# A change to a kernel

A Trainium2 kernel in raw Bass. Each change is traced through the code before it is run; then its result is given, and at the end why.

## The inputs

From the reference program:

~~~python
kernel_name = 'mk_xattn_seq_d2_seqx_r8_09b8d9'
~~~

The reference program's inputs, by name, type and shape:

~~~text
x: float32 [16, 128, 256]
ctx_2048: float32 [16, 128, 256]
L0_xattn_Wq: float32 [128, 128]
L0_xattn_Wk: float32 [128, 128]
L0_xattn_Wv: float32 [128, 128]
L0_xattn_Wo: float32 [128, 128]
L0_xattn_ln_q_g: float32 [128]
L0_xattn_ln_q_b: float32 [128]
L0_xattn_ln_kv_g: float32 [128]
L0_xattn_ln_kv_b: float32 [128]
L0_xattn_ffn_ln_g: float32 [128]
L0_xattn_ffn_ln_b: float32 [128]
L0_xattn_W1: float32 [128, 256]
L0_xattn_b1: float32 [256]
L0_xattn_W2: float32 [256, 128]
L0_xattn_b2: float32 [128]
L1_xattn_ln1_w: float32 [256]
L1_xattn_ln1_b: float32 [256]
L1_xattn_ln2_w: float32 [256]
L1_xattn_ln2_b: float32 [256]
L1_xattn_maa_x: float32 [256]
L1_xattn_maa_w1: float32 [256, 160]
L1_xattn_maa_w2: float32 [5, 32, 256]
L1_xattn_maa_stack: float32 [1, 5, 256]
L1_xattn_time_decay: float32 [256]
L1_xattn_td_w1: float32 [256, 64]
L1_xattn_td_w2: float32 [64, 256]
L1_xattn_u: float32 [32, 8, 1]
L1_xattn_Wr: float32 [256, 256]
L1_xattn_Wk: float32 [256, 256]
L1_xattn_Wv: float32 [256, 256]
L1_xattn_Wg: float32 [256, 256]
L1_xattn_Wo: float32 [256, 256]
L1_xattn_gn_w: float32 [256]
L1_xattn_gn_b: float32 [256]
L1_xattn_ffn_maa_k: float32 [256]
L1_xattn_ffn_maa_r: float32 [256]
L1_xattn_Wfk: float32 [256, 256]
L1_xattn_Wfr: float32 [256, 256]
L1_xattn_Wfv: float32 [256, 256]
~~~

## The kernel

This version passes the check below. Parts that the changes do not touch are left out, as marked.

~~~python
import math
import struct
import numpy as np
import concourse.bass as bass
from concourse import mybir
from contextlib import ExitStack
from dataclasses import dataclass
F32 = mybir.dt.float32
BF16 = mybir.dt.bfloat16
ACT = mybir.ActivationFunctionType
ALU = mybir.AluOpType
AX_X = mybir.AxisListType.X
# ... lines 13 to 33 left out
        self.slot = n % SLOTS
        self.use = n // SLOTS
# ... lines 36 to 39 left out
def attention(nc, env):
    sb, pb, sem, W = env["sb"], env["pb"], env["sem"], env["in"]
# ... lines 42 to 100 left out
    def tensor(pe, guests):
        def run(p):
            for s in range(UNITS):
# ... lines 104 to 115 left out
                for a in range(2):
                    if b:
                        qb, tp, hh = unit(s)
                        rows = slice(64 * hh, 64 * hh + ROWS)
# ... lines 120 to 123 left out
                    if cur:
                        kb, tp, hh = cunit(u)
                        rows = slice(64 * hh, 64 * hh + EROWS)
# ... lines 127 to 320 left out
    def sync(sp, guests):
        def run(p):
# ... lines 323 to 325 left out
            if l:
# ... lines 327 to 330 left out
                for w in range(2):
                    view = scr["stack"][l.slot, w].rearrange("(hh t d) m q -> hh (d m) t q", hh=2, d=D0)
                    for hh in range(2):
                        rows = slice(64 * hh, 64 * hh + ROWS)
# ... lines 335 to 397 left out
        self.slot = c % 2
        self.use = it + c // 2
def feed_forward(nc, env):
    sb, pb, sem, W, scr = env["sb"], env["pb"], env["sem"], env["in"], env["dram"]
    ident, half, epst = env["ident"], env["half"], env["epst"]
    wo, w1, w2, fvec = env["f_wo"], env["f_w1"], env["f_w2"], env["f_vec"]
    keep = env["keep"]
    den = env["den"]
    ctx_t = [keep(f"f_ctx{s}", [128, FP, T], F32) for s in range(2)]
    rden = [keep(f"f_rden{s}", [128, FP, T], F32) for s in range(2)]
    q_t = [keep(f"f_q{s}", [128, FP, T], F32) for s in range(2)]
# ... lines 409 to 428 left out
    def plan(v):
        def pair(off):
            return Pair(0, v + off) if 0 <= v + off < NPAIR else None
        return pair(1), pair(0), pair(-1), pair(-2)
# ... lines 433 to 567 left out
                dve.wait_ge(f_tok, a.n + 1)
                for j in range(4):
                    last = nc.vector.bn_stats(stats[:, j, :], t1[:, j, :])
                last.then_inc(f_stats, 1)
                dve.wait_ge(f_stats, a.n + 1)
                need(dve, f_rstd, a.n)
                need(dve, f_normed, a.n)
                nc.vector.tensor_copy(first[:, :], stats[:, 3, 0:1])
                for j in range(4):
                    last = nc.vector.bn_aggr(mv[:, j, :], stats[:, j, :])
                last.then_inc(f_aggr, 1)
            if c:
                dve.wait_ge(f_ff, c.n + 1)
                dve.wait_ge(f_rk, c.n + 1)
                need(dve, f_kept[c.slot], c.use * 16)
                nc.vector.tensor_tensor(o[c.slot][:, :, :].rearrange("p b q -> p (b q)"), O[:, :], rk[c.slot][:, :], ALU.add).then_inc(f_out, 1)
            if a:
                need(dve, f_out, a.n - 1)
                dve.wait_ge(f_r, a.n + 1)
                nc.vector.tensor_scalar(rk[a.slot][:, :], r[a.slot][:, :], fvec[:, 2:3], None, ALU.add).then_inc(f_rk, 1)
                dve.wait_ge(f_rstd, a.n + 1)
                need(dve, f_chan, a.n)
                for j in range(4):
                    last = nc.vector.tensor_scalar(xn[:, j, :], t1[:, j, :], mv[:, j, 0:1], rstd[:, j:j + 1], ALU.subtract, ALU.mult)
                last.then_inc(f_normed, 1)
        iterations(dve, run, {3: [lambda: invert(dve, NDEN - 1)], **then})
    return {"tensor": tensor, "scalar": scalar, "vector": vector, "gpsimd": gpsimd, "sync": sync,
            "load_denominators": load_denominators, "store_reciprocals": store_reciprocals, "load": load, "invert": invert, "kept": kept}
L1, E1, H1, S1 = 128, 256, 32, 8
EB = E1 // 128
GB = 2
NG = NB // GB
NMIX, DM, DD = 5, 32, 64
JH = 4
VECS = ("ln1_w", "ln1_b", "maa_x", "stack0", "stack1", "stack2", "stack3", "stack4", "time_decay", "u", "gn_w", "gn_b",
        "ln2_w", "ln2_b", "ffn_maa_k", "ffn_maa_r")
MIX_K, MIX_W, MIX_V, MIX_R, MIX_G = range(NMIX)
MIX_ORDER = (MIX_W, MIX_K, MIX_V, MIX_R, MIX_G)
def early_tiles(keep):
    N = GB * L1
    x_in = [keep(f"g_xin{i}", [128, GB, E1], F32) for i in range(2)]
# ... lines 609 to 615 stand in the diff
    sb, pb, sem, W, scr = env["sb"], env["pb"], env["sem"], env["in"], env["dram"]
    ident, half, epst = env["ident"], env["half"], env["epst"]
    w, vec, hvec = env["g_w"], env["g_vec"], env["g_hvec"]
    maa1, maa2, maa2b, td1, td2 = env["g_maa1"], env["g_maa2"], env["g_maa2b"], env["g_td1"], env["g_td2"]
    maa1x, headsum_u = env["g_maa1x"], env["g_headsum_u"]
    headsum, centre, headmean, hsel = env["g_headsum"], env["g_centre"], env["g_headmean"], env["g_hsel"]
    N = GB * L1
    def v(name, eb):
        return vec[:, eb, VECS.index(name):VECS.index(name) + 1]
    def t3(name):
        return sb(name, [128, EB, N], F32)
    def two(name):
        return [t3(f"{name}{i}") for i in range(2)]
    def bl(ap):
        return ap.rearrange("p (b l) -> p b l", b=GB)
    def cols(tile):
        return tile[:, :, :].rearrange("p a n -> p (a n)")
    x_in, st1, xn, sx, xa, th5, th5b, norms = env["early_tiles"]
# ... lines 634 to 640 stand in the diff
    UN = [(hb, jq) for jq in range(S1 // JH) for hb in range(EB)]
    NU = len(UN)
    vbc = [sb(f"g_vbc{i}", [128, JH, N], F32) for i in range(NU)]
    aS = [sb(f"g_a{i}", [128, JH, N], F32) for i in range(2)]
    SS = [sb(f"g_S{i}", [128, JH, N], F32) for i in range(2)]
    gth, ruk = t3("g_gth"), t3("g_ruk")
    gs, og = two("g_gs"), two("g_og")
    xres = [sb(f"g_xres{i}", [128, GB, E1], F32) for i in range(2)]
    st0 = [sb(f"g_st0_{i}", [128, EB, GB], F32) for i in range(2)]
    cent, sq, on, gated = t3("g_cent"), t3("g_sq"), t3("g_on"), t3("g_gated")
    sd, rg = sb("g_sd", [GB * H1, L1], F32), sb("g_rg", [GB * H1, L1], F32)
    x1 = sb("g_x1", [128, GB, E1], F32)
    xn2, xa2, sx2 = sb("g_xn2", [128, GB, E1], F32), sb("g_xa2", [128, EB, GB, L1 + 1], F32), t3("g_sx2t")
    xk, xr, kk = t3("g_xk"), t3("g_xr"), t3("g_kk")
    th2, y = sb("g_th2", [128, GB, E1], F32), sb("g_y", [128, GB, E1], F32)
    out_t = [sb(f"g_out{i}", [128, GB, E1], F32) for i in range(2)]
    def pair(bank):
        return bank[:, :].rearrange("p (a n) -> p a n", a=EB)
    DECAY, MIX, PROJ_A, PROJ_B, STATE, T6, T7 = pb[0], pb[1:3], pb[3], pb[4], pb[5], pb[6], pb[7]
    def feat(g):
        return STATE if isinstance(g.n, int) and g.n == 0 else PROJ_A
    usual = Output(cent, sq, on, gated, sd, rg, x1, xn2, xa2, sx2, xk, xr, kk, th2, y, T6, T7, 1)
    final = Output(xm[0][0], xm[1][0], xm[2][0], xm[3][0], z[0][0:GB * H1, 0:L1], z[1][0:GB * H1, 0:L1], ew, xn, xa[0], sx[0],
                   kT[0], vT[0], rT[0], x_in[0], x_in[1], MIX[0], MIX[1], 0)
    def stage(g):
        return final if isinstance(g.n, int) and g.n == NG - 1 else usual
    def spare(engine, done, count, g):
        if stage(g) is usual:
            need(engine, s[done], count)
    def spread_banks(o):
        return o.bank6[:, 0:L1], o.bank7[:, N:N + L1]
    NM = NMIX * EB
    def mix_bank(g, i):
        return pair(MIX[((g.slot * NM + i) // EB) % 2])[:, i % EB, :]
    def mix_buffer(g, i):
        return z[(g.slot * NM + i) % NZ][:, :]
    decay_set = sem("g_decay_set")
    x_ready, res_ready, s0_ready = ([sem(f"g_{k}{i}") for i in range(2)] for k in ("x_ready", "res_ready", "s0_ready"))
    g_out = [sem(f"g_out{i}") for i in range(2)]
    g_vin = [sem(f"g_vin{i}") for i in range(NU)]
    names = ("stats aggr var rstd off normed feat xa edge sx maa th5 xxx z xm proj evac projg gth gsd ewd kv edge2 scan rs summed ruk cb "
# ... lines 682 to 690 left out
    def iterations(engine, run, stop=NG):
# ... lines 692 to 700 left out
    def sync(sp, kept):
# ... lines 702 to 711 left out
        def run(x, e, f, m, t, u):
# ... lines 713 to 724 left out
            if f:
# ... lines 726 to 728 left out
                sp.wait_ge(s["evac"], f.n * PJ + J_V + 1)
                for i, (hb, jq) in enumerate(UN):
                    need(sp, s["kv"], f.n * NU - NU + i + 1)
                    for jl in range(JH):
                        src = vT[f.slot][H1 * jl + 16 * hb:H1 * jl + 16 * hb + 16, jq, :]
                        sp.dma_start(vbc[i][:, jl, :], src.unsqueeze(1).broadcast_to((16, S1, N))).then_inc(g_vin[i], 16)
# ... lines 735 to 740 left out
    def gpsimd(pool):
# ... lines 742 to 750 left out
        def key_value(i, m):
            hb = UN[i][0]
            if i == 0:
                pool.wait_ge(s0_ready[m.slot], m.use * 16 + 16)
                pool.wait_ge(s["evac"], m.n * PJ + J_K + 1)
            pool.wait_ge(g_vin[i], (m.n + 1) * 16 * JH)
            need(pool, s["scan"], m.n * NU + i - 1)
            key = bl(kT[m.slot][:, hb, :])[:, :, 0:L1 - 1].unsqueeze(1).broadcast_to((128, JH, GB, L1 - 1))
# ... lines 759 to 761 left out
            nc.gpsimd.tensor_tensor(a4[:, :, :, 1:L1], v4[:, :, :, 0:L1 - 1], key, ALU.mult).then_inc(s["kv"], 1)
# ... lines 763 to 775 left out
        def run(x, e, f, m, t, u):
            def mixed(i0, i1):
                if not f:
                    return
                for i in range(i0, i1):
                    mix, eb = MIX_ORDER[i // EB], i % EB
                    pool.wait_ge(s["z"], f.n * NM + i + 1)
                    nc.gpsimd.tensor_tensor(bl(xm[mix][f.slot][:, eb, :]), bl(mix_buffer(f, i)), xa[f.slot][:, eb, :, 1:L1 + 1], ALU.add).then_inc(s["xm"], 1)
# ... lines 784 to 798 left out
            mixed(6, 8)
            if f:
                need(pool, s["cb"], f.n)
                pool.wait_ge(s["evac"], f.n * PJ + J_R + 1)
                nc.gpsimd.tensor_tensor(cols(ruk), cols(rT[f.slot]), cols(kT[f.slot]), ALU.mult).then_inc(s["ruk"], 1)
                key_value(0, f)
            mixed(8, 10)
            if x:
                scale(x)
            if f:
                key_value(1, f)
        def everything():
            iterations(pool, run)
            key_value(2, LAST)
            output(BEFORE)
            key_value(3, LAST)
            gate(AHEAD)
            deviation(AHEAD)
            gate(LAST)
            deviation(LAST)
            output(AHEAD)
            output(LAST)
        return {NPAIR - 1: [lambda: scale(first)]}, everything
    def tensor(pe):
        def to_features(src, bank, ready, n, done):
            pe.wait_ge(s[ready], n + 1)
            for eb in range(EB):
                for b in range(GB):
                    last = nc.tensor.transpose(bank[:, eb * N + b * L1:eb * N + (b + 1) * L1], src[:, b, eb * 128:(eb + 1) * 128], ident[:, :])
            last.then_inc(s[done], 1)
        def features(e, f=None):
            if f:
                pe.wait_ge(s["evac"], f.n * PJ + J_K + 1)
            to_features(xn, feat(e), "normed", e.n, "feat")
        def mixing(e, f=None):
            if f:
                pe.wait_ge(s["evac"], f.n * PJ + J_R + 1)
            pe.wait_ge(s["xa"], e.n + 1)
            for eb in range(EB):
                nc.tensor.matmul(bl(feat(e)[:, 0:N]), maa1[:, eb, 0:128], xa[e.slot][:, eb, :, 1:L1 + 1], start=(eb == 0), stop=False)
            pe.wait_ge(s["sx"], e.n + 1)
            for eb in range(EB):
# ... lines 841 to 849 stand in the diff
            for ob in range(EB):
                for eb in range(EB):
                    last = nc.tensor.matmul(pair(bank)[:, ob, :], wt[:, eb, ob * 128:(ob + 1) * 128], xm[mix][g.slot][:, eb, :],
                                            start=(eb == 0), stop=(eb == EB - 1))
            last.then_inc(s[done], 1)
        def sums(m, i):
            hb, jq = UN[i]
            if i == 0:
                pe.wait_ge(s["cv"], m.n + 1)
            pe.wait_ge(s["rs"], m.n * NU + i + 1)
            for j in range(JH):
                last = nc.tensor.matmul(pair(STATE)[H1 * j:H1 * j + H1, jq, :], headsum[:, hb, 0:H1], SS[i % 2][:, j, :],
                                        start=(hb == 0), stop=(hb == EB - 1))
            last.then_inc(s["summed"], 1)
        def to_positions(src, wt, bank, done):
            for b in range(GB):
                for eb in range(EB):
                    last = nc.tensor.matmul(bank[:, b * E1:(b + 1) * E1], src[:, eb, b * L1:(b + 1) * L1], wt[:, eb, :],
                                            start=(eb == 0), stop=(eb == EB - 1))
            last.then_inc(s[done], 1)
        def centred(t):
            o = stage(t)
            pe.wait_ge(s["og"], t.n + 1)
            spare(pe, "th2", t.n, t)
            for jq in range(EB):
                for k in range(EB):
                    last = nc.tensor.matmul(pair(o.bank6)[:, jq, :], centre[:, (k != jq) * 1, :], og[t.slot][:, k, :], start=(k == 0), stop=(k == EB - 1))
            last.then_inc(s["cent"], 1)
        def variance(t):
            o = stage(t)
            pe.wait_ge(s["sq"], t.n + 1)
            spare(pe, "y", t.n, t)
            for jq in range(EB):
                for b in range(GB):
                    last = nc.tensor.matmul(o.bank7[H1 * b:H1 * b + H1, 0:L1], headmean[:, :], o.sq[:, jq, b * L1:(b + 1) * L1],
                                            start=(jq == 0), stop=(jq == EB - 1))
            last.then_inc(s["var2"], 1)
        def bonus(m):
            pe.wait_ge(s["ruk"], m.n + 1)
            need(pe, s["og"], m.n)
            for hb in range(EB):
                last = nc.tensor.matmul(pair(STATE)[:, 0, :], headsum_u[:, hb, :], ruk[:, hb, :], start=(hb == 0), stop=(hb == EB - 1))
            last.then_inc(s["cb"], 1)
        def gates(m):
            pe.wait_ge(s["evac"], m.n * PJ + J_V + 1)
            project(m, MIX_G, w["Wg"], PROJ_B, "projg")
        def spread(t):
            o = stage(t)
            pe.wait_ge(s["vg"], t.n + 1)
            for b in range(GB):
                r = slice(H1 * b, H1 * b + H1)
                last = nc.tensor.matmul(spread_banks(o)[b], hsel[r, :], o.rg[r, :], start=True, stop=True)
            last.then_inc(s["rb"], 1)
        def projected(t):
            o = stage(t)
            pe.wait_ge(s["gated"], t.n + 1)
            to_positions(o.gated, w["Wo"], o.bank7, "wo")
        def output_features(t):
            o = stage(t)
            to_features(o.xn2, o.bank6, "normed2", t.n, "feat2")
        def keys(t):
            o = stage(t)
            pe.wait_ge(s["xk"], t.n + 1)
            for ob in range(EB):
                for eb in range(EB):
                    last = nc.tensor.matmul(pair(o.bank7)[:, ob, :], w["Wfk"][:, eb, ob * 128:(ob + 1) * 128], o.xk[:, eb, :],
                                            start=(eb == 0), stop=(eb == EB - 1))
            last.then_inc(s["kkp"], 1)
        def receptance(t):
            o = stage(t)
            to_positions(o.xr, w["Wfr"], o.bank6, "rrp")
        def values(t):
            o = stage(t)
            pe.wait_ge(s["kk"], t.n + 1)
            to_positions(o.kk, w["Wfv"], o.bank7, "fvp")
        def run(x, e, f, m, t, u):
            def mixes(pair_of):
                i0 = MIX_ORDER.index(pair_of[0]) * EB
                need(pe, s["z"], f.n * NM + i0 + (len(pair_of) - 2) * EB)
                for eb in range(EB):
# ... lines 930 to 936 stand in the diff
                last.then_inc(s["xxx"], len(pair_of))
            if t:
                centred(t)
            if f:
                pe.wait_ge(s["th5"], f.n + 1)
                mixes((MIX_W, MIX_K))
            if m:
                bonus(m)
            if t:
                variance(t)
            if m:
                gates(m)
            if f:
                mixes((MIX_V, MIX_R))
# ... lines 951 to 957 stand in the diff
            if f:
                pe.wait_ge(s["evac"], f.n * PJ + J_HID + 1)
# ... lines 960 to 966 stand in the diff
            if m:
                sums(m, 0)
            if e:
                features(e, f)
            if f:
                pe.wait_ge(s["evac"], f.n * PJ + J_DECAY + 1)
                project(f, MIX_V, w["Wv"], PROJ_B, "proj")
            if m:
                sums(m, 1)
            if f:
                mixes((MIX_G,))
            if t:
                output_features(t)
            if f:
                if e:
                    pe.wait_ge(s["xa"], e.n + 1)
                else:
                    pe.wait_ge(s["evac"], f.n * PJ + J_K + 1)
                project(f, MIX_R, w["Wr"], PROJ_A, "proj")
            if m:
                sums(m, 2)
            if e:
                mixing(e, f)
            if t:
                keys(t)
            if e:
                last_mixing(e)
            if t:
                receptance(t)
            if m:
                sums(m, 3)
            if t:
                values(t)
        def everything():
            iterations(pe, run)
            bonus(LAST)
            centred(AHEAD)
            gates(LAST)
            variance(AHEAD)
            sums(LAST, 0)
            sums(LAST, 1)
            spread(AHEAD)
            sums(LAST, 2)
            sums(LAST, 3)
            centred(LAST)
            projected(AHEAD)
            variance(LAST)
            output_features(AHEAD)
            spread(LAST)
            projected(LAST)
            keys(AHEAD)
            receptance(AHEAD)
            output_features(LAST)
            values(AHEAD)
            keys(LAST)
            receptance(LAST)
            values(LAST)
        return {NPAIR: [lambda: features(first)], NPAIR + 1: [lambda: mixing(first), lambda: last_mixing(first)]}, everything
    def scalar(act):
        def normalise(n, i, src, dst, ready, done):
            _, _, rstd, off = norms[i]
            act.wait_ge(s[ready], n + 1)
            for b in range(GB):
                last = nc.scalar.activation(dst[:, b, :], src[:, b, :], ACT.Identity, bias=off[:, b:b + 1], scale=rstd[:, b:b + 1])
            last.then_inc(s[done], 1)
        def first_norm(e):
            need(act, s["feat"], e.n)
            normalise(e.n, 0, x_in[e.slot], xn, "off", "normed")
        def affine(e):
            need(act, s["sx"], e.n - 1)
            need(act, s["maa"], e.n - 1)
            need(act, s["xm"], e.n * NM - NM)
            act.wait_ge(x_ready[e.slot], e.use * 32 + 32)
            nc.scalar.activation(xa[e.slot][:, :, :, 0], st1[e.slot][:, :, :], ACT.Copy).then_inc(s["edge"], 1)
            act.wait_ge(s["feat"], e.n + 1)
            for eb in range(EB):
                last = nc.scalar.activation(xa[e.slot][:, eb, :, 1:L1 + 1], bl(pair(feat(e))[:, eb, :]), ACT.Identity, bias=v("ln1_b", eb), scale=v("ln1_w", eb))
            last.then_inc(s["xa"], 1)
# ... lines 1045 to 1051 stand in the diff
            act.wait_ge(s["cent"], t.n + 1)
            spare(act, "var2", t.n, t)
            nc.scalar.activation(cols(o.sq), o.bank6[:, :], ACT.Square)
            spare(act, "on", t.n, t)
            nc.scalar.activation(cols(o.cent), o.bank6[:, :], ACT.Copy).then_inc(s["sq"], 1)
        def deviations(t):
            o = stage(t)
            spare(act, "vg", t.n, t)
            act.wait_ge(s["var2"], t.n + 1)
            nc.scalar.activation(o.sd[:, :], o.bank7[0:GB * H1, 0:L1], ACT.Sqrt, bias=epst[0:GB * H1, 0:1]).then_inc(s["sd"], 1)
        def gate_tanh(m):
            need(act, s["gsd"], m.n * EB)
            act.wait_ge(s["projg"], m.n + 1)
            nc.scalar.activation(cols(gth), PROJ_B[:, :], ACT.Tanh, scale=0.5).then_inc(s["gth"], 1)
        def scaled(t):
            o = stage(t)
            act.wait_ge(s["on"], t.n + 1)
            for hb in range(EB):
                last = nc.scalar.activation(o.on[:, hb, :], o.on[:, hb, :], ACT.Identity, bias=hvec[:, hb, 1:2], scale=hvec[:, hb, 0:1])
            last.then_inc(s["on2"], 1)
        def output_norm(t):
            o = stage(t)
            spare(act, "feat2", t.n, t)
            normalise(t.n, o.norm, o.x1, o.xn2, "off2", "normed2")
        def output_affine(t):
            o = stage(t)
            spare(act, "xk", t.n, t)
            act.wait_ge(res_ready[t.slot], t.use * 32 + 32)
            nc.scalar.activation(o.xa2[:, :, :, 0], st0[t.slot][:, :, :], ACT.Copy).then_inc(s["edgec"], 1)
            act.wait_ge(s["feat2"], t.n + 1)
            for eb in range(EB):
                last = nc.scalar.activation(o.xa2[:, eb, :, 1:L1 + 1], bl(pair(o.bank6)[:, eb, :]), ACT.Identity, bias=v("ln2_b", eb), scale=v("ln2_w", eb))
            last.then_inc(s["xc"], 1)
        def squared_keys(t):
            o = stage(t)
            spare(act, "fvp", t.n, t)
            act.wait_ge(s["kkp"], t.n + 1)
            nc.scalar.activation(cols(o.kk), o.bank7[:, :], ACT.Relu).then_inc(s["kkr"], 1)
            act.wait_ge(s["kkr"], t.n + 1)
            nc.scalar.activation(cols(o.kk), cols(o.kk), ACT.Square).then_inc(s["kk"], 1)
        def receptance_tanh(t):
            o = stage(t)
            spare(act, "y", t.n, t)
            act.wait_ge(s["rrp"], t.n + 1)
            nc.scalar.activation(cols(o.th2), o.bank6[:, :], ACT.Tanh, scale=0.5).then_inc(s["th2"], 1)
        def run(x, e, f, m, t, u):
            def ready(j):
                act.wait_ge(s["proj"], f.n * PJ + j + 1)
            if t:
                squares(t)
                deviations(t)
            if m:
# ... lines 1104 to 1110 stand in the diff
                need(act, s["kv"], f.n * NU - NU)
                need(act, s["ruk"], f.n - 1)
                ready(J_K)
                nc.scalar.activation(cols(kT[f.slot]), PROJ_A[:, :], ACT.Copy).then_inc(s["evac"], 1)
                ready(J_DECAY)
                for eb in range(EB):
                    last = nc.scalar.activation(ew[:, eb, :], pair(PROJ_B)[:, eb, :], ACT.Exp, bias=v("time_decay", eb))
                last.then_inc(s["evac"], 1)
            if e:
                first_norm(e)
                affine(e)
            if f:
                need(act, s["kv"], f.n * NU - NU)
                need(act, s["cv"], f.n - 1)
                ready(J_V)
                nc.scalar.activation(cols(vT[f.slot]), PROJ_B[:, :], ACT.Copy).then_inc(s["evac"], 1)
            if t:
                output_norm(t)
                output_affine(t)
            if f:
                need(act, s["rs"], f.n * NU - NU)
                ready(J_R)
                nc.scalar.activation(cols(rT[f.slot]), PROJ_A[:, :], ACT.Copy).then_inc(s["evac"], 1)
            if t:
                squared_keys(t)
                receptance_tanh(t)
            if f:
                if isinstance(f.n, int) and f.n == 0:
                    act.wait_ge(decay_set, 1)
                need(act, s["scan"], f.n * NU)
                act.wait_ge(s["evac"], f.n * PJ + J_DECAY + 1)
                for eb in range(EB):
                    last = nc.scalar.activation(bl(pair(DECAY)[:, eb, :])[:, :, 1:L1], bl(ew[:, eb, :])[:, :, 0:L1 - 1], ACT.Exp, scale=-1.0)
                last.then_inc(s["ewd"], 1)
            if e:
                mixing_tanh(e)
        def everything():
            iterations(act, run)
            squares(AHEAD)
            gate_tanh(LAST)
            deviations(AHEAD)
            scaled(AHEAD)
# ... lines 1153 to 1164 left out
    def vector(dve, kept):
# ... lines 1166 to 1185 left out
        def shift(n, src, dst, ready, edge, done):
            dve.wait_ge(s[ready], n + 1)
            dve.wait_ge(s[edge], n + 1)
            nc.vector.tensor_tensor(dst[:, :, :].rearrange("p a (b l) -> p a b l", b=GB), src[:, :, :, 0:L1], src[:, :, :, 1:L1 + 1],
                                    ALU.subtract).then_inc(s[done], 1)
        def mixing_input(e):
            need(dve, s["maa"], e.n)
            need(dve, s["z"], e.n * NM - NM)
            shift(e.n, xa[e.slot], sx[e.slot], "xa", "edge", "sx")
        def scan(m, i):
# ... lines 1196 to 1200 left out
            for j in range(JH):
                last = nc.vector.tensor_tensor_scan(SS[i % 2][:, j, :], pair(DECAY)[:, hb, :], aS[i % 2][:, j, :], 0.0, ALU.mult, ALU.add)
            last.then_inc(s["scan"], 1)
        def received(m, i):
            hb = UN[i][0]
            dve.wait_ge(s["scan"], m.n * NU + i + 1)
            nc.vector.tensor_tensor(SS[i % 2][:, :, :], SS[i % 2][:, :, :], rT[m.slot][:, hb:hb + 1, :].broadcast_to((128, JH, N)), ALU.mult).then_inc(s["rs"], 1)
        def bonus(m):
            need(dve, s["cent"], m.n - 1)
            dve.wait_ge(s["cb"], m.n + 1)
            nc.vector.tensor_tensor(og[m.slot][:, :, :], STATE[:, 0:N].unsqueeze(1).broadcast_to((128, EB, N)), vT[m.slot][:, :, :], ALU.mult).then_inc(s["cv"], 1)
# ... lines 1212 to 1216 left out
        def normalised(t):
# ... lines 1218 to 1221 left out
            for b in range(GB):
                l = slice(b * L1, (b + 1) * L1)
                last = nc.vector.tensor_tensor(o.on[:, :, l], o.cent[:, :, l], spread_banks(o)[b].unsqueeze(1).broadcast_to((128, EB, L1)), ALU.mult)
            last.then_inc(s["on"], 1)
        def gates(m):
            need(dve, s["gated"], m.n - 1)
            dve.wait_ge(s["gth"], m.n + 1)
            nc.vector.scalar_tensor_tensor(cols(gs[m.slot]), cols(gth), 1.0, PROJ_B[:, :], ALU.add, ALU.mult).then_inc(s["gsd"], EB)
# ... lines 1230 to 1240 left out
        def shifted(t):
# ... lines 1242 to 1246 left out
            for dst, name in ((o.xk, "ffn_maa_k"), (o.xr, "ffn_maa_r")):
                for eb in range(EB):
                    last = nc.vector.scalar_tensor_tensor(bl(dst[:, eb, :]), bl(o.sx2[:, eb, :]), v(name, eb), o.xa2[:, eb, :, 1:L1 + 1], ALU.mult, ALU.add)
# ... lines 1250 to 1259 left out
        def run(x, e, f, m, t, u):
            def mix(i0, i1):
                if not f:
                    return
                for i in range(i0, i1):
                    kind, eb = MIX_ORDER[i // EB], i % EB
                    need(dve, s["xm"], f.n * NM + i - NZ + 1)
                    if eb == 0:
                        dve.wait_ge(s["xxx"], f.n * NMIX + i // EB + 1)
                    nc.vector.scalar_tensor_tensor(mix_buffer(f, i), mix_bank(f, i), v(f"stack{kind}", eb), sx[f.slot][:, eb, :], ALU.add, ALU.mult).then_inc(s["z"], 1)
            if isinstance(f, Pair) and isinstance(f.n, int) and f.n == 0:
                kept(dve, NPAIR)
                nc.vector.memset(pair(DECAY).rearrange("p a (b l) -> p a b l", b=GB)[:, :, :, 0], 0.0).then_inc(decay_set, 1)
# ... lines 1273 to 1316 left out
            received(LAST, 0)
            bonus(LAST)
            scan(LAST, 1)
            received(LAST, 1)
            inverse(AHEAD)
            scan(LAST, 2)
            received(LAST, 2)
            normalised(AHEAD)
            gates(LAST)
            scan(LAST, 3)
            received(LAST, 3)
            summed(LAST)
            residual(AHEAD)
            inverse(LAST)
            output_offset(AHEAD)
            normalised(LAST)
            shifted(AHEAD)
            residual(LAST)
            output_offset(LAST)
            shifted(LAST)
            output(AHEAD)
            output(LAST)
        return {NPAIR - 1: [lambda: first_statistics(first)], NPAIR: [lambda: first_norm(first)],
                NPAIR + 1: [lambda: mixing_input(first)]}, everything
    return {"tensor": tensor, "scalar": scalar, "vector": vector, "gpsimd": gpsimd, "sync": sync}
def program(nc, W):
    persistent = ExitStack()
    with persistent:
        sem = lambda name: persistent.enter_context(nc.semaphore(name))
        sb = lambda name, shape, dt: persistent.enter_context(nc.sbuf_tensor(name, shape, dt))
        env = {"sem": sem, "in": W, "sb": sb}
        env["pb"] = [persistent.enter_context(nc.psum_tensor(f"bank{i}", [128, 512], F32)) for i in range(8)]
        env["dram"] = {
            "stack": nc.dram_tensor("stack_scratch", [SLOTS, 2, 128, NTERM, T], BF16).ap(),
            "q": nc.dram_tensor("q_scratch", [NB, C, T], F32).ap(),
            "raw": nc.dram_tensor("raw_scratch", [NB, 128, 4, T], F32).ap(),
            "rden": nc.dram_tensor("rden_scratch", [NB, 4, D0, 4, T], F32).ap(),
            "x1": nc.dram_tensor("x1_scratch", [NB, C, T], F32).ap(),
        }
        ident, ident_b = sb("ident", [128, 128], F32), sb("ident_b", [128, 128], BF16)
        half, epst = sb("minus_half", [128, 128], F32), sb("eps", [128, 16], F32)
        zero = sb("zero", [128, 1, 1], F32)
# ... lines 1359 to 1366 stand in the diff
            env[name] = sb(name, shape, F32)
        env["g_w"] = {name: sb("g_" + name, [128, EB, E1], F32) for name in MATS}
        env["g_hvec"] = sb("g_hvec", [128, EB, 2], F32)
        env["g_maa1x"], env["g_headsum_u"] = sb("g_maa1x", [128, EB, NMIX * DM], F32), sb("g_headsum_u", [128, EB, 128], F32)
        loads = [(env[name], W[name]) for name in shapes] + [(env["g_w"][name], W["g_" + name]) for name in MATS]
        weights_in, consts_in, const_set, derived_set = sem("weights_in"), sem("consts_in"), sem("const_set"), sem("derived_weights_set")
        ident_cast = sem("ident_cast")
        env.update(consts_in=consts_in, const_set=const_set, nconst=16 * 5, pos_in=sem("pos_in"), ident_cast=ident_cast, weights_in=weights_in, nweights=16 * len(loads))
        env["keep"] = sb
        env["den"] = [sb(f"den{k}", [128, T], F32) for k in range(NDEN)]
        env["early_tiles"] = early_tiles(sb)
        phases = []
        for phase in (attention, feed_forward, recurrent):
            with ExitStack() as arena:
                env["sb"] = lambda name, shape, dt: arena.enter_context(nc.sbuf_tensor(name, shape, dt))
                phases.append(phase(nc, env))
        block = persistent.enter_context(nc.Block())
        @block.sync
        def _(sp):
            phases[0]["tables"](sp)
            for tile, src in loads:
                sp.dma_start(tile[tuple(slice(None) for _ in tile.shape)], src).then_inc(weights_in, 16)
            ffn = phases[1]
            def denominators(k):
                phases[0]["stored"](sp, DEN_CHUNKS[k][1])
                ffn["load_denominators"](sp, k)
            def opening_pairs():
                ffn["load"](sp, 0)
                ffn["load"](sp, 1)
            def reciprocals_and_pair():
                ffn["store_reciprocals"](sp, 1)
                ffn["load"](sp, 2)
            phases[0]["sync"](sp, {11: lambda: denominators(0), 12: lambda: ffn["store_reciprocals"](sp, 0),
                                   14: lambda: denominators(1), 15: opening_pairs, 16: reciprocals_and_pair, 17: lambda: ffn["load"](sp, 3)})
            phases[1]["sync"](sp)
            phases[2]["sync"](sp, phases[1]["kept"])
        @block.gpsimd
        def _(pool):
            nc.gpsimd.memset(half[:, :], -0.5).then_inc(const_set, 1)
            nc.gpsimd.memset(epst[:, :], EPS).then_inc(const_set, 1)
            nc.gpsimd.memset(zero[:, :, :], 0.0).then_inc(const_set, 1)
# ... lines 1408 to 1430 left out
        def _(dve):
            phases[0]["clear"](dve)
            invert = phases[1]["invert"]
            phases[0]["vector"](dve, {(12, 12): lambda: invert(dve, 0), (15, 12): lambda: invert(dve, 1)})
            dve.wait_ge(weights_in, 16 * len(loads))
            i = VECS.index("gn_w")
            nc.vector.tensor_scalar(env["g_hvec"][:, :, :], env["g_vec"][:, :, i:i + 2], 0.5, None, ALU.mult).then_inc(derived_set, 1)
            for eb in range(EB):
                for dst, src, name in (("g_maa1x", "g_maa1", "maa_x"), ("g_headsum_u", "g_headsum", "u")):
                    k = VECS.index(name)
                    nc.vector.tensor_scalar(env[dst][:, eb, :], env[src][:, eb, :], env["g_vec"][:, eb, k:k + 1], None, ALU.mult)
            wfv = env["g_w"]["Wfv"]
            nc.vector.tensor_scalar(wfv[:, :, :], wfv[:, :, :], 0.5, None, ALU.mult).then_inc(derived_set, 1)
            first_group, rest = phases[2]["vector"](dve, phases[1]["kept"])
            phases[1]["vector"](dve, first_group)
            rest()
MATS = ("Wk", "Wv", "Wr", "Wg", "Wo", "Wfk", "Wfr", "Wfv")
def arrays_for(inputs):
    a = {k: np.asarray(v) for k, v in inputs.items()}
    p0, p1 = "L0_xattn_", "L1_xattn_"
    out = {k: a[k] for k in (p0 + "Wq", p0 + "Wk", p0 + "Wv")}
    out["ln"] = np.stack([a[p0 + k] for k in ("ln_q_g", "ln_q_b", "ln_kv_g", "ln_kv_b")], axis=1)
    x, ctx = a["x"], a["ctx_2048"]
    out["x_ctx"] = np.stack([x, ctx], axis=1).reshape(NB, 2, C, NQB, 128).transpose(0, 4, 1, 3, 2)
    pos = np.arange(T, dtype=np.float32)[:, None]
    ang = pos * np.exp(np.arange(0, C, 2, dtype=np.float32) * np.float32(-math.log(10000.0) / C))
    table = np.zeros((T, C), np.float32)
    table[:, 0::2], table[:, 1::2] = np.sin(ang), np.cos(ang)
    out["pos"] = table.reshape(NQB, 128, C).transpose(1, 0, 2)
    out["ident"] = np.eye(128, dtype=np.float32)
    rows = [(2 * g + j % 2 + NTILE * (j // 2)) * D0 + d for j in range(4) for d in range(D0) for g in range(4)]
    out["f_wo"] = a[p0 + "Wo"][rows]
    out["f_w1"] = a[p0 + "W1"]
    out["f_w2"] = np.ascontiguousarray(a[p0 + "W2"].reshape(F0, 128, C).transpose(1, 0, 2))
    out["f_vec"] = np.stack([a[p0 + "ffn_ln_g"], a[p0 + "ffn_ln_b"], a[p0 + "b2"], *a[p0 + "b1"].reshape(F0, 128)], axis=1)
    def halves(m):
        return np.ascontiguousarray(m.reshape(EB, 128, -1).transpose(1, 0, 2))
    by_j = np.arange(E1).reshape(H1, S1).T.reshape(-1)
    vecs = {n: a[p1 + n] for n in VECS if p1 + n in a}
    vecs.update({n: a[p1 + n][by_j] for n in ("gn_w", "gn_b")})
    vecs["u"] = a[p1 + "u"].reshape(E1)
    vecs.update({f"stack{f}": a[p1 + "maa_stack"][0, f] for f in range(NMIX)})
# ... lines 1473 to 1480 stand in the diff
    r = np.arange(128)
    out["g_headsum"] = np.stack([r[:, None] // S1 + 16 * hb == r[None, :] % H1 for hb in range(EB)], axis=1).astype(np.float32)
    same = (r[:, None] % H1 == r[None, :] % H1).astype(np.float32)
    out["g_centre"] = np.stack([np.eye(128) - same / S1, -same / S1], axis=1).astype(np.float32)
    out["g_headmean"] = (r[:, None] % H1 == np.arange(H1)[None, :]).astype(np.float32) / np.float32(S1)
    out["g_hsel"] = (np.arange(GB * H1)[:, None] % H1 == r[None, :] % H1).astype(np.float32)
    state = ctx[:, 0:2].reshape(NG, GB, 2, EB, 128).transpose(2, 0, 4, 3, 1).reshape(2, NG, 128, -1)
    out["st0"], out["st1"] = state[0], state[1]
    out["s0"] = np.ascontiguousarray(ctx[:, 2:2 + S1].reshape(NG, GB, EB, 128, S1).transpose(0, 3, 2, 4, 1).reshape(NG, 128, -1))
    return {k: np.ascontiguousarray(v) for k, v in out.items()}
def kernel(**inputs):
    import concourse.bacc as bacc
    from concourse.bass_utils import run_bass_kernel_spmd
    nc = bacc.Bacc("TRN2", target_bir_lowering=False, num_devices=1)
    arrays = {"in_" + k: v for k, v in arrays_for(inputs).items()}
    W = {k[3:]: nc.dram_tensor(k, v.shape, mybir.dt.from_np(v.dtype), kind="ExternalInput").ap() for k, v in arrays.items()}
    W["out"] = nc.dram_tensor("result", (NB, L1, E1), F32, kind="ExternalOutput").ap()
    program(nc, W)
    r = run_bass_kernel_spmd(nc, [arrays], core_ids=[0])
    return r.results[0]["result"]
~~~

## The check

Each version is built for the chip and then run in the instruction-level simulator with its race detector on. The run must end, and the outputs must be finite and agree with the reference within bounds. A version can fail by a data race, a semaphore race, a deadlock, NaN or inf, wrong values, a read of memory that it has not written, or a refusal by the build. The simulator fills memory that was never written with NaN and refuses most reads of bytes that still belong to an earlier tile.

## Change 1, to the kernel above

~~~diff
--- before.py
+++ after.py
@@ -609,7 +609,7 @@
     st1 = [keep(f"g_st1_{i}", [128, EB, GB], F32) for i in range(2)]
     xn, sx = keep("g_xn", [128, GB, E1], F32), [keep(f"g_sx{i}", [128, EB, N], F32) for i in range(2)]
     xa = [keep(f"g_xa_{i}", [128, EB, GB, L1 + 1], F32) for i in range(2)]
-    th5, th5b = keep("g_th5", [128, N], F32), keep("g_th5b", [DM, N], F32)
+    th5, th5b = keep("g_th5", [128, N], F32), keep("g_th5b", [GB * DM, L1], F32)
     norms = [(keep(f"g_stats{i}", [128, GB, 6], F32), keep(f"g_mv{i}", [128, GB, 2], F32), keep(f"g_rstd{i}", [128, GB], F32), keep(f"g_off{i}", [128, GB], F32)) for i in range(2)]
     return x_in, st1, xn, sx, xa, th5, th5b, norms
 def recurrent(nc, env):
@@ -634,7 +634,7 @@
     NZ = 4
     z = [sb(f"g_z{i}", [128, N], F32) for i in range(NZ)]
     xm = [two(f"g_xm{f}_") if f == MIX_G else [t3(f"g_xm{f}")] * 2 for f in range(NMIX)]
-    tdh = sb("g_tdh", [DD, N], F32)
+    tdh = sb("g_tdh", [GB * DD, L1], F32)
     ew = t3("g_ew")
     kT, vT, rT = two("g_k"), two("g_v"), two("g_r")
     s0 = [sb(f"g_s0_{i}", [128, EB, S1, GB], F32) for i in range(2)]
@@ -841,9 +841,12 @@
                 nc.tensor.matmul(feat(e)[:, 0:N], maa1x[:, eb, 0:128], sx[e.slot][:, eb, :], start=False, stop=(eb == EB - 1))
         def last_mixing(e):
             for eb in range(EB):
-                nc.tensor.matmul(bl(feat(e)[0:DM, N:2 * N]), maa1[:, eb, 128:160], xa[e.slot][:, eb, :, 1:L1 + 1], start=(eb == 0), stop=False)
+                for b in range(GB):
+                    nc.tensor.matmul(feat(e)[DM * b:DM * b + DM, N:N + L1], maa1[:, eb, 128:160], xa[e.slot][:, eb, b, 1:L1 + 1], start=(eb == 0), stop=False)
             for eb in range(EB):
-                last = nc.tensor.matmul(feat(e)[0:DM, N:2 * N], maa1x[:, eb, 128:160], sx[e.slot][:, eb, :], start=False, stop=(eb == EB - 1))
+                for b in range(GB):
+                    last = nc.tensor.matmul(feat(e)[DM * b:DM * b + DM, N:N + L1], maa1x[:, eb, 128:160], sx[e.slot][:, eb, b * L1:(b + 1) * L1],
+                                            start=False, stop=(eb == EB - 1))
             last.then_inc(s["maa"], 1)
         def project(g, mix, wt, bank, done):
             pe.wait_ge(s["xm"], g.n * NM + (MIX_ORDER.index(mix) + 1) * EB)
@@ -930,7 +933,9 @@
                     for k, mix in enumerate(pair_of):
                         out = mix_bank(f, i0 + k * EB + eb)
                         if mix == MIX_G:
-                            last = nc.tensor.matmul(out, maa2b[:, eb * 128:(eb + 1) * 128], th5b[:, :], start=True, stop=True)
+                            for b in range(GB):
+                                r = slice(DM * b, DM * b + DM)
+                                last = nc.tensor.matmul(out[:, b * L1:(b + 1) * L1], maa2b[r, eb * 128:(eb + 1) * 128], th5b[r, :], start=True, stop=True, tile_position=(DM * b, 0))
                         else:
                             r = slice(DM * mix, DM * mix + DM)
                             last = nc.tensor.matmul(out, maa2[r, eb * 128:(eb + 1) * 128], th5[r, :], start=True, stop=True, tile_position=(DM * mix, 0))
@@ -951,7 +956,8 @@
                 pe.wait_ge(s["xm"], f.n * NM + EB)
                 need(pe, s["evac"], f.n * PJ)
                 for eb in range(EB):
-                    last = nc.tensor.matmul(PROJ_A[0:DD, 0:N], td1[:, eb, :], xm[MIX_W][0][:, eb, :], start=(eb == 0), stop=(eb == EB - 1))
+                    for b in range(GB):
+                        last = nc.tensor.matmul(PROJ_A[DD * b:DD * b + DD, 0:L1], td1[:, eb, :], xm[MIX_W][0][:, eb, b * L1:(b + 1) * L1], start=(eb == 0), stop=(eb == EB - 1))
                 last.then_inc(s["proj"], 1)
             if t:
                 spread(t)
@@ -960,7 +966,9 @@
                 project(f, MIX_K, w["Wk"], PROJ_A, "proj")
                 need(pe, s["gsd"], f.n * EB)
                 for ob in range(EB):
-                    last = nc.tensor.matmul(pair(PROJ_B)[:, ob, :], td2[:, ob * 128:(ob + 1) * 128], tdh[:, :], start=True, stop=True)
+                    for b in range(GB):
+                        r = slice(DD * b, DD * b + DD)
+                        last = nc.tensor.matmul(pair(PROJ_B)[:, ob, b * L1:(b + 1) * L1], td2[r, ob * 128:(ob + 1) * 128], tdh[r, :], start=True, stop=True, tile_position=(DD * b, 0))
                 last.then_inc(s["proj"], 1)
             if t:
                 projected(t)
@@ -1045,7 +1053,7 @@
         def mixing_tanh(e):
             need(act, s["xxx"], e.n * NMIX)
             act.wait_ge(s["maa"], e.n + 1)
-            nc.scalar.activation(th5b[:, :], feat(e)[0:DM, N:2 * N], ACT.Tanh)
+            nc.scalar.activation(th5b[:, :], feat(e)[0:GB * DM, N:N + L1], ACT.Tanh)
             nc.scalar.activation(th5[:, :], feat(e)[:, 0:N], ACT.Tanh).then_inc(s["th5"], 1)
         def squares(t):
             o = stage(t)
@@ -1104,7 +1112,7 @@
                 gate_tanh(m)
             if f:
                 ready(J_HID)
-                nc.scalar.activation(tdh[:, :], PROJ_A[0:DD, 0:N], ACT.Tanh).then_inc(s["evac"], 1)
+                nc.scalar.activation(tdh[:, :], PROJ_A[0:GB * DD, 0:L1], ACT.Tanh).then_inc(s["evac"], 1)
             if t:
                 scaled(t)
             if f:
@@ -1359,8 +1367,8 @@
         env.update(ident=ident, ident_b=ident_b, half=half, epst=epst, zero=zero)
         shapes = {
             "f_wo": [128, C], "f_w1": [128, 2 * C], "f_w2": [128, F0, C], "f_vec": [128, 3 + F0],
-            "g_vec": [128, EB, len(VECS)], "g_maa1": [128, EB, NMIX * DM], "g_maa2": [128, E1], "g_maa2b": [DM, E1],
-            "g_td1": [128, EB, DD], "g_td2": [DD, E1], "g_headsum": [128, EB, 128], "g_centre": [128, 2, 128],
+            "g_vec": [128, EB, len(VECS)], "g_maa1": [128, EB, NMIX * DM], "g_maa2": [128, E1], "g_maa2b": [GB * DM, E1],
+            "g_td1": [128, EB, DD], "g_td2": [GB * DD, E1], "g_headsum": [128, EB, 128], "g_centre": [128, 2, 128],
             "g_headmean": [128, H1], "g_hsel": [GB * H1, 128],
         }
         for name, shape in shapes.items():
@@ -1473,8 +1481,8 @@
     out["g_vec"] = halves(np.stack([vecs[n] for n in VECS], axis=1))
     out["g_maa1"] = halves(a[p1 + "maa_w1"])
     out["g_maa2"] = a[p1 + "maa_w2"][0:4].reshape(128, E1)
-    out["g_maa2b"] = a[p1 + "maa_w2"][4]
-    out["g_td1"], out["g_td2"] = halves(a[p1 + "td_w1"]), a[p1 + "td_w2"]
+    out["g_maa2b"] = np.concatenate([a[p1 + "maa_w2"][4]] * GB)
+    out["g_td1"], out["g_td2"] = halves(a[p1 + "td_w1"]), np.concatenate([a[p1 + "td_w2"]] * GB)
     for n in MATS:
         m = a[p1 + n].T
         out["g_" + n] = halves(m[:, by_j] if n in ("Wv", "Wg") else m[by_j] if n == "Wo" else m)
~~~

### Trace

1. The hunks, in order:
   - `th5b` goes from [32, 256] to [64, 128].
   - `tdh` goes from [64, 256] to [128, 128].
   - `last_mixing` splits by group half `b`, writing `feat(e)` partitions 0-31 and 32-63, columns 256-383.
   - The `MIX_G` branch of `mixes` becomes two matmuls per `eb`, contracting partitions 0-31 and 32-63, with `tile_position=(DM * b, 0)`.
   - The hidden decay matmul writes `PROJ_A` partitions 0-63 and 64-127, columns 0-127.
   - The `td2` matmul becomes two per `ob`, contracting partitions 0-63 and 64-127 into `PROJ_B`.
   - The two tanh reads take the new PSUM shapes.
   - The shapes of `g_maa2b` and `g_td2` double in partitions, and their host arrays are concatenated twice.

2. Tiles and weights. GB=2, DM=32, DD=64, L1=128, N=256. `th5b` falls from 1024 to 512 bytes per partition, and so does `tdh`. `g_maa2b` keeps 256 columns on 64 partitions and `g_td2` keeps 256 on 128, so per-partition space does not grow. Who writes the new upper rows? The host array of `maa_w2[4]` becomes [64, 256] and `td_w2` becomes [128, 256]. Each equals its tile shape, and the `loads` loop copies the whole tile with 16 on `weights_in`. The number of loads is unchanged. Rows 32-63 and 64-127 hold the needed second copy.

3. `last_mixing`. At eb=0, b=0 writes quadrant 0 with start and b=1 writes quadrant 1 with start. At eb=1 the xa matmuls add, and four sx matmuls follow with start False. Does the b=1 start clear the b=0 bits? The Trainium skill's PSUM page states that `first_mm` clears the bank only on the quadrants written, and the two halves are in different quadrants. The finished `feat(e)[:, 0:N]` group loses bits but no data. All these matmuls contract 128 partitions, so they share the full row span and differ only in column tile. `s["maa"]` rises once, on the last of them, so `mixing_tanh` sees both halves.

4. `mixing_tanh` reads `feat(e)[0:64, 256:384]`, 64x128, into `th5b` 64x128. Row p of half b is feature p at positions of b, all freshly written. Reuse is held by `need(act, s["xxx"], e.n * NMIX)`: the count reaches NMIX per group only after `MIX_G`, whose increment sits on the last matmul of the new loop. The later `th5` tanh carries the increment on the same engine, as before the change. The values and order of this handoff hold.

5. Hidden decay matmul. At eb=0, b=0 starts quadrants 0-1 and b=1 starts quadrants 2-3 of bank 3. At eb=1 each half accumulates. The loop order eb-outer, b-inner is safe because the zero regions differ. The contraction is 128, M=64, at output partitions 0 and 64. The tanh reads `PROJ_A[0:128, 0:128]` into `tdh`, all written, after `ready(J_HID)`. Its `evac` increment gates both `project(f, MIX_K, ...)` and the `td2` matmuls.

6. The start flags in the `MIX_G` branch. For eb=0, `out` is 128x256 in one bank; b=0 writes columns 0-127, b=1 writes columns 128-255, each with start and stop. The second start clears bits of the first output, but nothing accumulates there afterwards, so the arithmetic is right. The `td2` loop is the same: four disjoint column ranges of `PROJ_B`, each a single matmul.

7. Row tiles in the `MIX_G` branch. Which rows of the array and which bank does each matmul use? With slot 0 and i0=8, i is 8 then 9, so `((0 + i) // 2) % 2` is 0 both times: MIX[0] = pb[1]. The issue sequence is row tile 0 to pb[1], row tile 32 to pb[1], row tile 0 to pb[1], row tile 32 to pb[1]. All write partitions 0-127. With slot 1, (10+8)//2=9 gives pb[2], again one bank throughout. No wait stands between any two of them.

8. Does TensorE program order close this? The Trainium skill's page on the tensor engine says matmuls on different row groups run concurrently, with starts about 4 ns apart, while one streams its columns. Its PSUM page says different row tiles cannot access the same bank at once, that software must synchronise them, and that two such writes into one bank x quadrant raise a collision. Starting and finishing in order still lets the streams overlap. Disjoint columns do not help, since conflict goes by bank and quadrant.

9. Do the neighbouring row-tiled calls have this pattern? `mixes((MIX_W, MIX_K))` with slot 0 issues row 32 to pb[1], row 0 to pb[2], row 32 to pb[1], row 0 to pb[2]: at each change of row tile the bank changes. V and R issue row 64 to pb[1] and row 96 to pb[2] likewise. `spread` contracts rows 0-31 and 32-63, and `spread_banks` sends one to `o.bank6` and the other to `o.bank7`. Before the change, `MIX_G` used only row tile 0. So the same-bank alternation is new here.

10. The `td2` loop. For ob=0: rows 0-63 to pb[4], then rows 64-127 to pb[4]; ob=1 repeats it. Again there are four matmuls, tiles (0,0) and (64,0), one bank, all four quadrants, no wait. `need(pe, s["gsd"], ...)` stands ahead of all four and orders only the vector reader of the bank. This place comes first in a group trip, before `mixes((MIX_G,))`.

11. Operand legality. `maa2b[r]` and `th5b[r]` start at partition 32 for b=1, matching position 32; `td2[r]` and `tdh[r]` start at 64, matching position 64. K=32 and K=64 fit their tiles, and outputs start at partition 0. Nothing printed suggests a refusal.

12. Weighing. Shapes, values, accumulation bits and semaphore counts all hold. The unclosed fault is two row tiles writing one bank with nothing between them, in the `td2` loop at the first recurrent group and then in `MIX_G`. It arises on every group. The expected result is a PSUM bank conflict between TensorE writes; the remaining doubt is whether the checker treats same-queue matmuls as ordered.

Verdict before the run: it fails with a data race (chance of passing: 25 in 100).

### Result

The version failed with a data race.

~~~text
PsumBankConflict: PSUM bank conflict (core 0): PE WRITE(bank4) and the earlier PE WRITE(bank4) both use PSUM bank 4, partitions 0-31, and nothing orders them: the earlier instruction is PE instruction #1833 and engine PE is only synchronized with PE instructions through #1828. PSUM collision: two Tensor Engine matmuls from different row tiles (stationary operands at SBUF partitions 0 and 64, tiling mode 64x128) write the same PSUM bank quadrant (partitions 0-127 and 0-127) without ordering. The PE array runs different row tiles of one tiling mode concurrently; on trn2 this is NRT error 1004 (PSUM_COLLISION) at 4 or more fp32 columns per matmul and silently wrong sums at 1-2 columns.
Prior Instruction I-4338 :  PE Matmult out=[dt.float32@bank4_set:[[512, 128], [1, 128]]] in=[dt.float32@g_tdh_set:[[128, 64], [1, 128]], dt.float32@g_td2_set:[[256, 64], [1, 128]]] start_tensor_calc=True stop_tensor_calc=True tile_size=(64, 128) tile_position=(0, 0) 
Current Instruction I-4339 :  PE Matmult out=[dt.float32@bank4_set+128:[[512, 128], [1, 128]]] in=[dt.float32@g_tdh_set+8192:[[128, 64], [1, 128]], dt.float32@g_td2_set+16384:[[256, 64], [1, 128]]] start_tensor_calc=True stop_tensor_calc=True tile_size=(64, 128) tile_position=(64, 0) 
~~~

## Trying a fix

Steps 7, 8 and 10 found this fault. The message names the `td2` loop: I-4338 uses rows 0-63, I-4339 rows 64-127, both write bank4, and PE is synchronized only through #1828, before #1833. `MIX_G` repeats it. Each needs one completion wait between row tiles, with `b` outermost.

~~~diff
--- before.py
+++ after.py
@@ -676,4 +676,5 @@
         return z[(g.slot * NM + i) % NZ][:, :]
     decay_set = sem("g_decay_set")
+    row_tile_done = sem("g_row_tile_done")
     x_ready, res_ready, s0_ready = ([sem(f"g_{k}{i}") for i in range(2)] for k in ("x_ready", "res_ready", "s0_ready"))
     g_out = [sem(f"g_out{i}") for i in range(2)]
@@ -930,12 +931,18 @@
                 i0 = MIX_ORDER.index(pair_of[0]) * EB
                 need(pe, s["z"], f.n * NM + i0 + (len(pair_of) - 2) * EB)
-                for eb in range(EB):
-                    for k, mix in enumerate(pair_of):
-                        out = mix_bank(f, i0 + k * EB + eb)
-                        if mix == MIX_G:
-                            for b in range(GB):
-                                r = slice(DM * b, DM * b + DM)
-                                last = nc.tensor.matmul(out[:, b * L1:(b + 1) * L1], maa2b[r, eb * 128:(eb + 1) * 128], th5b[r, :], start=True, stop=True, tile_position=(DM * b, 0))
-                        else:
+                if MIX_G in pair_of:
+                    for b in range(GB):
+                        r = slice(DM * b, DM * b + DM)
+                        if b == 1:
+                            pe.wait_ge(row_tile_done, f.n * 2 + 2)
+                        for eb in range(EB):
+                            out = mix_bank(f, i0 + eb)
+                            last = nc.tensor.matmul(out[:, b * L1:(b + 1) * L1], maa2b[r, eb * 128:(eb + 1) * 128], th5b[r, :], start=True, stop=True, tile_position=(DM * b, 0))
+                        if b == 0:
+                            last.then_inc(row_tile_done, 1)
+                else:
+                    for eb in range(EB):
+                        for k, mix in enumerate(pair_of):
+                            out = mix_bank(f, i0 + k * EB + eb)
                             r = slice(DM * mix, DM * mix + DM)
                             last = nc.tensor.matmul(out, maa2[r, eb * 128:(eb + 1) * 128], th5[r, :], start=True, stop=True, tile_position=(DM * mix, 0))
@@ -966,8 +973,12 @@
                 project(f, MIX_K, w["Wk"], PROJ_A, "proj")
                 need(pe, s["gsd"], f.n * EB)
-                for ob in range(EB):
-                    for b in range(GB):
-                        r = slice(DD * b, DD * b + DD)
+                for b in range(GB):
+                    r = slice(DD * b, DD * b + DD)
+                    if b == 1:
+                        pe.wait_ge(row_tile_done, f.n * 2 + 1)
+                    for ob in range(EB):
                         last = nc.tensor.matmul(pair(PROJ_B)[:, ob, b * L1:(b + 1) * L1], td2[r, ob * 128:(ob + 1) * 128], tdh[r, :], start=True, stop=True, tile_position=(DD * b, 0))
+                    if b == 0:
+                        last.then_inc(row_tile_done, 1)
                 last.then_inc(s["proj"], 1)
             if t:
~~~

The second row tile now starts only after the first has completed, in both loops. Each group raises `row_tile_done` to `f.n * 2 + 1` in the `td2` loop and to `f.n * 2 + 2` in `MIX_G`, always before the matching wait, so no deadlock arises. SBUF use does not change. The remaining risks are the one extra semaphore against the core's limit and a fault hidden behind the first; both look small. Chance of passing: 85 in 100.

The patched version passed the check.

The run confirms that the patched version passes the check; it was not run on a chip. It does not prove the `MIX_G` wait by itself, since no run tested that hunk alone. The patch cures the fault: the second row tile starts after the first has completed. It gives up the overlap of the two row tiles and one semaphore. The split by halves stays whole, and the printed code shows no other place to mend.

## Why change 1 failed

The deciding rule is in the Trainium skill's PSUM page and in the message: different row tiles may not access one bank at once, and software must order them. Before the change, the `td2` and `MIX_G` products each used one row tile, and the other `mixes` calls changed bank with the row tile. A chip would be harmed: the page measured error 1004 at 4 or more columns, and these matmuls have 128.

The trace in hindsight. The forecast before the run was right, and by the real cause: steps 7, 8 and 10 decided it. Step 10 is false where it says that the `gsd` wait "orders only the vector reader of the bank": the vector `gates` waits on `gth`, which `gate_tanh` increments after its own read of `PROJ_B`, so the ScalarE reader is ordered too. The result settles the doubt in step 12: the checker does not take same-queue matmuls from different row tiles of one tiling mode as ordered when they write the same PSUM bank quadrant. No run reported `MIX_G` by itself; the patched version orders it as well. The column-tile splits of `last_mixing` and of the hidden decay matmul, cleared in steps 3 and 5, remain in the patched version and passed in the simulator.

To carry over. When a change splits a matmul's contraction rows into row tiles, list the PSUM bank and quadrants of every two matmuls from different row tiles of one tiling mode that have no completion wait or explicit drain between them, adjacent or not: two row tiles of one tiling mode into one bank and quadrant need ordering, even on one queue and at disjoint columns.
